# A change to a kernel

A Trainium2 kernel in raw Bass. Each change is traced through the code before it is run; then its result is given, and at the end why.

## The inputs

From the reference program:

~~~python
kernel_name = 'mk_perceiver_d1_seqx_r4_97f606'
~~~

The reference program's inputs, by name, type and shape:

~~~text
x: float32 [1, 128, 256]
ctx_1024: float32 [1, 12544, 256]
L0_xattn_Wq: float32 [256, 256]
L0_xattn_bq: float32 [256]
L0_xattn_Wk: float32 [256, 256]
L0_xattn_bk: float32 [256]
L0_xattn_Wv: float32 [256, 256]
L0_xattn_bv: float32 [256]
L0_xattn_Wo: float32 [256, 256]
L0_xattn_bo: float32 [256]
L0_attn_in_proj_w: float32 [1024, 256]
L0_attn_in_proj_b: float32 [1024]
L0_attn_conv_w: float32 [512, 1, 4]
L0_attn_conv_b: float32 [512]
L0_attn_dt_w: float32 [512, 512]
L0_attn_dt_b: float32 [512]
L0_attn_b_w: float32 [512, 512]
L0_attn_c_w: float32 [512, 512]
L0_attn_A_log: float32 [512]
L0_attn_D_param: float32 [512]
L0_attn_out_w: float32 [256, 512]
L0_attn_out_b: float32 [256]
L0_ffn_W_exp: float32 [256, 1024]
L0_ffn_b_exp: float32 [1024]
L0_ffn_up_weights: float32 [10, 512, 2, 2]
L0_ffn_up_bias: float32 [1024]
L0_ffn_down_weights: float32 [10, 512, 2, 2]
L0_ffn_W_con: float32 [1024, 256]
L0_ffn_b_con: float32 [256]
L0_ffn_down_bias: float32 [256]
~~~

## The kernel

This version passes the check below. Parts that the changes do not touch are left out, as marked.

~~~python
from contextlib import ExitStack
import concourse.bass as bass
from concourse import mybir
F32 = mybir.dt.float32
F32R = mybir.dt.float32r
ALU = mybir.AluOpType
ACT = mybir.ActivationFunctionType
AX_X = mybir.AxisListType.X
P = 128
D = 256
DC = D // P
NQ = 128
NK = 12544
H = 16
DH = D // H
TK = 128
CT = 2
CK = TK * CT
NCH = NK // CK
GP = 4
VW = 32
STACK = 3
K_COPIES = 2 * GP
ONE_ROW = 32 * STACK
INNER = 512
IC = INNER // P
TAPS = 4
HID = 1024
HC = HID // P
STAGES = 10
LN_EPS = 1e-5
assert NCH * CK == NK and NCH % 2 == 1 and H * DH == D and 4 * 32 == P
def perceiver_block(nc: bass.Bass, A):
    with ExitStack() as ctx:
        def sb(name, shape, dt=F32):
            return ctx.enter_context(nc.sbuf_tensor(name, shape, dt))
        def pb(name, shape, dt=F32):
            return ctx.enter_context(nc.psum_tensor(name, shape, dt))
        def sem(name):
            return ctx.enter_context(nc.semaphore(name))
        ident = sb("ident", [P, P])
        side = sb("side", [P, 2])
        x_tok = sb("x_tok", [P, D])
# ... lines 44 to 51 left out
        wo = sb("wo", [P, DC, D])
# ... lines 53 to 57 left out
        bk = sb("bk", [P, 2])
        bv2 = sb("bv2", [P, CT, D])
        bo = sb("bo", [P, D])
# ... lines 61 to 63 left out
        q_stack = sb("q_stack", [P, 2, GP, 2, NQ], F32R)
        raw = [sb(f"raw{i}", [P, DC, CK]) for i in range(2)]
        c_hi = [sb(f"c_hi{i}", [P, DC, CK], F32R) for i in range(2)]
        c_lo = [sb(f"c_lo{i}", [P, DC, CK], F32R) for i in range(2)]
        k_hi = [sb(f"k_hi{i}", [P, 2, CK], F32R) for i in range(2)]
        k_stack = [sb(f"k_stack{i}", [P, 2, GP, CK], F32R) for i in range(2)]
        v_sb = [sb(f"v_sb{i}", [P, CT, H, VW]) for i in range(2)]
        probs = [sb(f"probs{i}", [P, 8, NQ]) for i in range(4)]
        mx = sb("mx", [P, H])
        neg_max = sb("neg_max", [H, NQ], F32R)
        acc_sb = sb("acc_sb", [P, 4, NQ])
        r_sum = sb("r_sum", [P, H])
        attn = sb("attn", [P, D])
        attn_T = sb("attn_T", [P, DC, NQ])
        x1 = sb("x1", [P, D])
        in_w = sb("in_w", [P, DC, 2 * INNER])
        in_b = sb("in_b", [P, 2 * IC])
        conv_w = sb("conv_w", [P, IC, TAPS])
        conv_b = sb("conv_b", [P, IC])
# ... lines 83 to 110 left out
        acc = pb("acc", [P, 4, NQ])
        scores = [pb(f"scores{i}", [P, 2 * 512]) for i in range(2)]
        k_ps = [pb(f"k_ps{i}", [P, 2, CK]) for i in range(2)]
        v_ps = pb("v_ps", [P, CT, D])
        x_in, consts_in, wq_in, wk_in, wv_in, wo_in, mixer_in, ffn_in = (sem(n) for n in (
            "x_in", "consts_in", "wq_in", "wk_in", "wv_in", "wo_in", "mixer_in", "ffn_in"))
        raw_in = [sem("raw_in0"), sem("raw_in1")]
        stacked = [sem("stacked0"), sem("stacked1")]
        wk_split, wv_split = sem("wk_split"), sem("wv_split")
        split_hi, split = sem("split_hi"), sem("split")
        k_done, v_done = sem("k_done"), sem("v_done")
        k_hi_done, k_lo_done = sem("k_hi_done"), sem("k_lo_done")
        v_ready = sem("v_ready")
        scored, exped, weighed = sem("scored"), sem("exped"), sem("weighed")
        pool_const = sem("pool_const")
# ... lines 126 to 128 left out
        max_scored, max_read, max_turned, shift_ready, shift_in = (sem(n) for n in (
            "max_scored", "max_read", "max_turned", "shift_ready", "shift_in"))
        acc_copied, acc_turned, attn_ready, attn_turned, attn_T_ready, wo_done, x1_ready = (sem(n) for n in (
            "acc_copied", "acc_turned", "attn_ready", "attn_turned", "attn_T_ready", "wo_done", "x1_ready"))
# ... lines 133 to 138 left out
            sem(n) for n in ("y_ready", "out_proj_done", "h_done", "h_ready", "gelu_ready", "con_done",
                             "y_out_ready", "out_written"))
        stage_in = [sem("stage_in0"), sem("stage_in1")]
        butterfly = sem("butterfly")
        rows_in = sem("rows_in")
        butterflies_done = sem("butterflies_done")
        e_turned, e_copied = sem("e_turned"), sem("e_copied")
        dve_step, act_step = sem("dve_step"), sem("act_step")
        def row_on_all(name):
            return A[name].partition_broadcast(P)
        def per_channel(tile, n, width):
            return tile[:, 0:n].unsqueeze(2).broadcast_to([P, n, width])
        block = ctx.enter_context(nc.Block())
        LAST = NCH - 1
        class Chunk:
            def __init__(self, c, par, nth, number=None):
                self.c, self.par, self.nth, self.number = c, par, nth, number
            def later(self, n):
                return Chunk(self.c + n, (self.par + n) % 2, self.nth + (n + self.par) // 2,
                             None if self.number is None else self.number + n)
            def has(self, n):
                return self.number is None or self.number + n <= LAST
        def peeled(c):
            return Chunk(c, c % 2, c // 2 + 1, c)
        def over_chunks(eng, step):
            step(peeled(0))
            with eng.Fori(0, (NCH - 5) // 2) as n:
                step(Chunk(2 * n + 1, 1, n + 1))
                step(Chunk(2 * n + 2, 0, n + 2))
            for c in range(NCH - 4, NCH):
                step(peeled(c))
        def wait_from(eng, s, value, k, first):
            if k.number is None or k.number >= first:
                eng.wait_ge(s, value)
        @block.sync
        def _(sp):
            def load_context(k):
                wait_from(sp, split, k.c - 1, k, 2)
                sp.dma_start(raw[k.par][:, :, :],
                             A["ctx"][bass.ds(k.c, 1), :, :, :].rearrange("c p k n -> (c p) k n")
                             ).then_inc(raw_in[k.par], 16)
            def stack_k(k):
                sp.wait_ge(k_hi_done, k.c + 1)
                wait_from(sp, scored, 4 * k.c - 4, k, 2)
                for r in range(2):
                    for j in range(GP):
                        sp.dma_start(k_stack[k.par][32 * r:32 * r + 32, :, j, :].bitcast(F32),
                                     k_hi[k.par][32 * j:32 * j + 32, :, :].bitcast(F32)).then_inc(stacked[k.par], 16)
            sp.dma_start(x_tok[:, :], A["x"][0]).then_inc(x_in, 16)
            sp.dma_start(ident[:, :], A["ident"]).then_inc(consts_in, 16)
            sp.dma_start(wk[:, :, :], A["wk"]).then_inc(wk_in, 16)
            load_context(peeled(0))
            sp.dma_start(bk[:, :], A["bk"]).then_inc(wk_in, 16)
            sp.dma_start(side[:, :], A["side"]).then_inc(consts_in, 16)
            sp.dma_start(wq[:, :, :], A["wq"]).then_inc(wq_in, 16)
            sp.dma_start(bq[:, :], A["bq"]).then_inc(wq_in, 16)
            load_context(peeled(1))
            sp.dma_start(wv[:, :, :], A["wv"]).then_inc(wv_in, 16)
            for t in range(CT):
                sp.dma_start(bv2[:, t, :], row_on_all("bv")).then_inc(wv_in, 16)
            sp.wait_ge(q_ready, 4)
            for r, part in enumerate((q_hi, q_lo, q_hi)):
                for j in range(GP):
                    sp.dma_start(q_stack[32 * r:32 * r + 32, :, j, :, :].bitcast(F32),
                                 part[32 * j:32 * j + 32, :, :, :].bitcast(F32)).then_inc(q_stacked, 16)
            stack_k(peeled(0))
            stack_k(peeled(1))
            load_context(peeled(2))
            load_context(peeled(3))
            sp.dma_start(wo[:, :, :], A["wo"]).then_inc(wo_in, 16)
            sp.dma_start(bo[:, :], row_on_all("bo")).then_inc(wo_in, 16)
            for to, name in ((in_w, "in_w"), (dt_w, "dt_w"), (b_w, "b_w"), (c_w, "c_w"),
                             (out_w, "out_w"), (conv_w, "conv_w")):
                sp.dma_start(to[:, :, :], A[name]).then_inc(mixer_in, 16)
            for to, name in ((in_b, "in_b"), (conv_b, "conv_b"), (dt_b, "dt_b"), (a_log, "a_log"),
                             (d_par, "d_par")):
                sp.dma_start(to[:, :], A[name]).then_inc(mixer_in, 16)
            sp.dma_start(out_b[:, :], row_on_all("out_b")).then_inc(mixer_in, 16)
            sp.dma_start(up_bias[:, :], A["up_bias"]).then_inc(ffn_in, 16)
            sp.dma_start(out_bias[:, 0, :], row_on_all("b_con")).then_inc(ffn_in, 16)
            sp.dma_start(out_bias[:, 1, :], row_on_all("down_bias")).then_inc(ffn_in, 16)
            sp.wait_ge(shift_ready, 1)
            sp.dma_start(q_stack[ONE_ROW:ONE_ROW + 1, :, :, :, :].rearrange("o g j s q -> o (g j s q)")
                         .bitcast(F32), neg_max[:, :].bitcast(F32)).then_inc(shift_in, 16)
            def step(k):
                if k.has(4):
                    load_context(k.later(4))
                if k.has(2):
                    stack_k(k.later(2))
            over_chunks(sp, step)
            sp.wait_ge(y_out_ready, 1)
            sp.dma_start(A["out"][0], y_out[:, :]).then_inc(out_written, 16)
            sp.wait_ge(out_written, 16)
        @block.tensor
        def _(pe):
            def project_k(k):
                pe.wait_ge(split, k.c + 1)
                wait_from(pe, k_lo_done, k.c - 1, k, 2)
                terms = ((wk_hi, c_hi), (wk_lo, c_hi), (wk_hi, c_lo))
                for g in range(2):
                    n = 0
                    for w, c in terms:
                        for kc in range(DC):
                            last = pe.matmul(k_ps[k.par][:, g, :], w[:, kc, g * P:(g + 1) * P],
                                             c[k.par][:, kc, :], start=(n == 0), stop=(n == 5))
                            n += 1
                last.then_inc(k_done, 1)
            def project_v(k):
                pe.wait_ge(split, k.c + 1)
                wait_from(pe, v_ready, k.c, k, 1)
                terms = ((c_hi, wv_hi), (c_hi, wv_lo), (c_lo, wv_hi))
                for t in range(CT):
                    n = 0
                    for c, w in terms:
                        for kc in range(DC):
                            last = pe.matmul(v_ps[:, t, :], c[k.par][:, kc, t * TK:(t + 1) * TK],
                                             w[:, kc, :], start=(n == 0), stop=(n == 5))
                            n += 1
                last.then_inc(v_done, 1)
            def score(k, i):
                t, g = i // 2, i % 2
                if i == 0:
                    pe.wait_ge(stacked[k.par], 16 * K_COPIES * k.nth)
                    pe.wait_ge(k_lo_done, k.c + 1)
                for j in range(GP):
                    last = pe.matmul(scores[i % 2][:, j * 2 * NQ:(j + 1) * 2 * NQ],
                                     k_stack[k.par][:, g, j, t * TK:(t + 1) * TK],
                                     q_stack[:, g, j, :, :], start=True, stop=True)
                last.then_inc(scored, 1)
            def weigh(k, i, begin=False):
                t, g = i // 2, i % 2
                for h in range(8):
                    last = pe.matmul(acc[32 * (h % 4):32 * (h % 4) + VW, 2 * g + h // 4, :],
                                     v_sb[k.par][:, t, 8 * g + h, :], probs[i][:, h, :],
                                     start=(begin and h < 4), stop=False, skip_group_check=True)
                last.then_inc(weighed, 1)
            def turn(to, src, n, rows=P):
                return pe.transpose(to, src, ident[0:rows, 0:rows])
            pe.wait_ge(wk_split, 1)
            project_k(peeled(0))
            pe.wait_ge(consts_in, 32)
            def turn_normed(nth, to):
                pe.wait_ge(xn_ready, nth)
                for kc in range(DC):
                    last = pe.transpose(to[:, kc * NQ:(kc + 1) * NQ], xn_tok[:, kc * P:(kc + 1) * P],
                                        ident[:, :])
                last.then_inc(xn_turned, 1)
                pe.wait_ge(xn_T_ready, nth)
            turn_normed(1, scores[0])
            pe.wait_ge(wq_in, 32)
# ... lines 289 to 294 left out
            project_v(peeled(0))
            project_k(peeled(1))
            pe.wait_ge(q_stacked, 16 * STACK * GP)
            pe.wait_ge(pool_const, 1)
            pe.wait_ge(stacked[0], 16 * K_COPIES)
            pe.wait_ge(k_lo_done, 1)
            for b in range(4):
                if b >= 2:
                    pe.wait_ge(max_read, b - 1)
                for i in range(4):
                    last = pe.matmul(scores[b % 2][:, i * CK:(i + 1) * CK],
                                     q_stack[:, b // 2, 2 * (b % 2) + i // 2, i % 2, :],
                                     k_stack[0][:, b // 2, 2 * (b % 2) + i // 2, :], start=True, stop=True)
                last.then_inc(max_scored, 1)
            pe.wait_ge(max_read, 4)
            pe.transpose(acc[0:H, 0, :], mx[:, :], ident[:, :]).then_inc(max_turned, 1)
            pe.wait_ge(shift_in, 16)
            def step(k):
                if k.has(1):
                    project_v(k.later(1))
                for i in range(4):
                    if k.number != 0 or i >= 2:
                        pe.wait_ge(exped, 4 * k.c + i - 1)
                    score(k, i)
                    if i < 2:
                        if k.number != 0:
                            weigh(k.later(1), i + 2)
                    else:
                        if i == 2:
                            pe.wait_ge(v_ready, k.c + 1)
                        weigh(k, i - 2, begin=(k.number == 0 and i == 2))
                    if i == 1 and k.has(2):
                        project_k(k.later(2))
            over_chunks(pe, step)
            for i in (2, 3):
                pe.wait_ge(exped, 4 * LAST + i + 1)
                weigh(peeled(LAST), i)
            pe.wait_ge(acc_copied, 1)
            for b in range(4):
                last = pe.transpose(scores[0][:, b * P:(b + 1) * P], acc_sb[:, b, :], ident[:, :])
            last.then_inc(acc_turned, 1)
            pe.wait_ge(attn_ready, 1)
            for kc in range(DC):
                last = pe.transpose(scores[1][:, kc * NQ:(kc + 1) * NQ], attn[:, kc * P:(kc + 1) * P],
                                    ident[:, :])
            last.then_inc(attn_turned, 1)
            pe.wait_ge(attn_T_ready, 1)
            pe.wait_ge(wo_in, 32)
            for kc in range(DC):
                last = pe.matmul(v_ps[:, 0, :], attn_T[:, kc, :], wo[:, kc, :],
                                 start=(kc == 0), stop=(kc == DC - 1))
            last.then_inc(wo_done, 1)
            turn_normed(2, scores[1])
            pe.wait_ge(mixer_in, 16 * 12)
            for e in range(2 * IC):
# ... lines 350 to 390 left out
            last.then_inc(con_done, 1)
        @block.scalar
        def _(act):
            def k_high(k):
                act.wait_ge(k_done, k.c + 1)
                wait_from(act, stacked[k.par], 16 * K_COPIES * (k.nth - 1), k, 2)
                for g in range(2):
                    last = act.activation(k_hi[k.par][:, g, :], k_ps[k.par][:, g, :], ACT.Identity,
                                          bias=bk[:, g:g + 1])
                last.then_inc(k_hi_done, 1)
            def root(nth):
                act.wait_ge(var_ready, nth)
                act.activation(std[:, :], var[:, :], ACT.Sqrt).then_inc(std_ready, 1)
            root(1)
            act.wait_ge(wk_in, 32)
            k_high(peeled(0))
            k_high(peeled(1))
            act.wait_ge(max_turned, 1)
            act.activation(neg_max[:, :], acc[0:H, 0, :], ACT.Copy, scale=-1.0).then_inc(shift_ready, 1)
            def step(k):
                for i in range(4):
                    act.wait_ge(scored, 4 * k.c + i + 1)
                    if k.number != 0:
                        act.wait_ge(weighed, 4 * k.c + i - 3)
                    act.activation(probs[i][:, :, :].rearrange("p h q -> p (h q)"), scores[i % 2][:, :],
                                   ACT.Exp, scale=DH ** -0.5).then_inc(exped, 1)
                    if i == 1 and k.has(2):
                        k_high(k.later(2))
            over_chunks(act, step)
            act.wait_ge(weighed, 4 * NCH)
            act.activation(acc_sb[:, :, :], acc[:, :, :], ACT.Copy).then_inc(acc_copied, 1)
            root(2)
            act.wait_ge(mixer_in, 16 * 12)
            act.activation(neg_a[:, :], a_log[:, :], ACT.Exp).then_inc(act_step, 1)
            act.wait_ge(act_step, 1)
            act.activation(neg_a[:, :], neg_a[:, :], ACT.Copy, scale=-1.0).then_inc(neg_a_ready, 1)
            act.wait_ge(in_done_z, 1)
            for e in range(IC):
# ... lines 429 to 431 left out
            act.wait_ge(z_ready, 1)
            act.activation(z_exp[:, :, :], z[:, :, :], ACT.Exp, scale=-1.0).then_inc(z_exped, 1)
            act.wait_ge(conv_ready, 1)
            act.activation(c_exp[:, :, :], conv[:, :, :], ACT.Exp, scale=-1.0).then_inc(conv_exped, 1)
# ... lines 436 to 444 left out
            act.activation(c_t[:, :, :].rearrange("p e n -> p (e n)"),
                           v_ps[:, :, :].rearrange("p t n -> p (t n)"), ACT.Tanh).then_inc(c_ready, 1)
            act.wait_ge(act_step, 2)
            act.activation(dt_e[:, :, :], dt_e[:, :, :], ACT.Ln, bias=1.0).then_inc(dt_log, 1)
            act.wait_ge(dt_arg, 1)
            act.activation(decay[:, :, :], dt_x[:, :, :], ACT.Exp).then_inc(decay_ready, 1)
            root(3)
            act.wait_ge(h_ready, 1)
            act.activation(gelu[:, :, :], h_pre[:, :, :], ACT.Gelu).then_inc(gelu_ready, 1)
        @block.vector
        def _(dve):
            steps = [0]
            def chain(ins):
                steps[0] += 1
                ins.then_inc(dve_step, 1)
                dve.wait_ge(dve_step, steps[0])
            def split_weights(hi, lo, w):
                chain(dve.tensor_copy(hi[:, :, :], w[:, :, :]))
                return dve.tensor_tensor(lo[:, :, :], w[:, :, :], hi[:, :, :], ALU.subtract)
            def split_context(k):
                dve.wait_ge(raw_in[k.par], 16 * k.nth)
                if k.number is None or k.number >= 2:
                    dve.wait_ge(k_done, k.c - 1)
                    dve.wait_ge(v_done, k.c - 1)
                dve.tensor_copy(c_hi[k.par][:, :, :], raw[k.par][:, :, :]).then_inc(split_hi, 1)
                dve.wait_ge(split_hi, k.c + 1)
                dve.tensor_tensor(c_lo[k.par][:, :, :], raw[k.par][:, :, :], c_hi[k.par][:, :, :],
                                  ALU.subtract).then_inc(split, 1)
            def k_low(k):
                dve.wait_ge(k_hi_done, k.c + 1)
                wait_from(dve, scored, 4 * k.c - 4, k, 2)
                for g in range(2):
                    for j in range(GP):
                        pair = slice(32 * j, 32 * j + 32)
                        last = dve.scalar_tensor_tensor(
                            out=k_stack[k.par][64:96, g, j, :], in0=k_ps[k.par][pair, g, :],
                            scalar=bk[pair, g:g + 1], in1=k_hi[k.par][pair, g, :],
                            op0=ALU.add, op1=ALU.subtract)
                last.then_inc(k_lo_done, 1)
            def v_out(k):
                dve.wait_ge(v_done, k.c + 1)
                wait_from(dve, weighed, 4 * k.c - 4, k, 2)
                dve.tensor_tensor(v_sb[k.par][:, :, :, 0:DH].rearrange("p t h d -> p (t h) d"),
                                  v_ps[:, :, :].rearrange("p t (h d) -> p (t h) d", d=DH),
                                  bv2[:, :, :].rearrange("p t (h d) -> p (t h) d", d=DH),
                                  ALU.add).then_inc(v_ready, 1)
            def layer_norm(src, nth, ps):
                chain(dve.bn_stats(stats[:, :], src[:, :]))
                chain(dve.bn_aggr(mv[:, :], stats[:, :]))
                dve.tensor_scalar(var[:, :], mv[:, 1:2], LN_EPS, None, ALU.add).then_inc(var_ready, 1)
                dve.wait_ge(std_ready, nth)
                chain(dve.reciprocal(rstd[:, :], std[:, :]))
                chain(dve.scalar_tensor_tensor(out=newton[:, :], in0=rstd[:, :], scalar=var[:, 0:1],
                                               in1=rstd[:, :], op0=ALU.mult, op1=ALU.mult))
                chain(dve.tensor_scalar(newton[:, :], newton[:, :], -0.5, 1.5, ALU.mult, ALU.add))
                chain(dve.tensor_tensor(rstd[:, :], rstd[:, :], newton[:, :], ALU.mult))
                dve.tensor_scalar(xn_tok[:, :], src[:, :], mv[:, 0:1], rstd[:, 0:1],
                                  ALU.subtract, ALU.mult).then_inc(xn_ready, 1)
                dve.wait_ge(xn_turned, nth)
                dve.tensor_copy(xn_T[:, :, :], ps[:, 0:DC * NQ].rearrange("p (k n) -> p k n", k=DC)
                                ).then_inc(xn_T_ready, 1)
# ... lines 506 to 520 left out
            for s in range(2):
                dve.scalar_tensor_tensor(out=q_lo[:, :, s, :], in0=q_T[:, :, :], scalar=side[:, s:s + 1],
                                         in1=q_hi[:, :, s, :], op0=ALU.mult,
                                         op1=ALU.subtract).then_inc(q_ready, 1)
            dve.wait_ge(wv_in, 48)
            split_weights(wv_hi, wv_lo, wv).then_inc(wv_split, 1)
# ... lines 527 to 530 left out
            split_context(peeled(2))
            for b in range(4):
                dve.wait_ge(max_scored, b + 1)
                dve.tensor_reduce(mx[:, 4 * b:4 * b + 4],
                                  scores[b % 2][:, :].rearrange("p (h n) -> p h n", h=4), AX_X,
                                  ALU.max).then_inc(max_read, 1)
            def step(k):
                if k.has(1):
                    v_out(k.later(1))
                if k.has(3):
                    split_context(k.later(3))
                if k.has(2):
                    k_low(k.later(2))
            over_chunks(dve, step)
            dve.wait_ge(wo_in, 32)
            chain(dve.tensor_tensor(x1[:, :], x_tok[:, :], bo[:, :], ALU.add))
            dve.wait_ge(acc_turned, 1)
            heads = scores[0][:, 0:512].rearrange("p (h c) -> p h c", c=VW)
            chain(dve.reciprocal(r_sum[:, :], heads[:, :, DH]))
            dve.tensor_tensor(attn[:, :].rearrange("p (h d) -> p h d", d=DH), heads[:, :, 0:DH],
                              per_channel(r_sum, H, DH), ALU.mult).then_inc(attn_ready, 1)
            dve.wait_ge(attn_turned, 1)
            dve.tensor_copy(attn_T[:, :, :], scores[1][:, 0:DC * NQ].rearrange("p (k n) -> p k n", k=DC)
                            ).then_inc(attn_T_ready, 1)
            dve.wait_ge(wo_done, 1)
            chain(dve.tensor_tensor(x1[:, :], x1[:, :], v_ps[:, 0, :], ALU.add))
            layer_norm(x1, 2, scores[1])
            dve.wait_ge(mixer_in, 16 * 12)
            chain(dve.tensor_tensor(x2[:, :], x1[:, :], out_b[:, :], ALU.add))
            dve.wait_ge(in_done_x, 1)
            dve.wait_ge(in_done_z, 1)
            dve.wait_ge(pool_const, 1)
            chain(dve.tensor_tensor(xb[:, :, TAPS - 1:], scores[0][:, 0:512].rearrange("p (e n) -> p e n", e=IC),
                                    per_channel(in_b, IC, NQ), ALU.add))
# ... lines 565 to 626 left out
            def chain(ins):
                steps[0] += 1
                ins.then_inc(butterfly, 1)
                pool.wait_ge(butterfly, steps[0])
# ... lines 631 to 648 left out
            def load_stage(n):
                name, row, _, _ = plan[n]
                pool.dma_start(stage_w[n % 2][:, :, :].rearrange("p a n -> p (a n)"),
                               A[name][row].partition_broadcast(P)).then_inc(stage_in[n % 2], 16)
# ... lines 653 to 672 left out
def kernel(**inputs):
# ... lines 674 to 678 left out
    def rows(w):
        return np.ascontiguousarray(w.reshape(-1, P, w.shape[1]).transpose(1, 0, 2))
    def cols(b):
        return np.ascontiguousarray(b.reshape(-1, P).T)
    def stages(w, down):
        out = []
        for s in range(STAGES):
            v = w[s].reshape(HID // 2 ** (s + 1), 2 ** s, 2, 2)
            v = v.transpose(3, 0, 2, 1) if down else v.transpose(2, 0, 3, 1)
            out.append(v.reshape(2 * HID))
        return np.stack(out[::-1] if down else out)
    ctx = get["ctx_1024"][0]
# ... lines 691 to 714 left out
    A = {k: nc.dram_tensor(k + "_dram", a.shape, F32, kind="ExternalInput").ap() for k, a in arrays.items()}
    A["out"] = nc.dram_tensor("out_dram", (1, NQ, D), F32, kind="ExternalOutput").ap()
# ... lines 717 to 720 left out
~~~

## The check

Each version is built for the chip and then run in the instruction-level simulator with its race detector on. The run must end, and the outputs must be finite and agree with the reference within bounds. A version can fail by a data race, a semaphore race, a deadlock, NaN or inf, wrong values, a read of memory that it has not written, or a refusal by the build. The simulator fills memory that was never written with NaN and refuses most reads of bytes that still belong to an earlier tile.

## Change 1, to the kernel above

~~~diff
--- before.py
+++ after.py
@@ -29,6 +29,7 @@
 HC = HID // P
 STAGES = 10
 LN_EPS = 1e-5
+SUM_LIMIT = 1e30
 assert NCH * CK == NK and NCH % 2 == 1 and H * DH == D and 4 * 32 == P
 def perceiver_block(nc: bass.Bass, A):
     with ExitStack() as ctx:
@@ -75,7 +76,12 @@
         r_sum = sb("r_sum", [P, H])
         attn = sb("attn", [P, D])
         attn_T = sb("attn_T", [P, DC, NQ])
+        x_bo = sb("x_bo", [P, D])
         x1 = sb("x1", [P, D])
+        ok = sb("ok", [P, H])
+        ok_row = sb("ok_row", [P, 1])
+        ok_all = sb("ok_all", [1, 1])
+        ok_flag = sb("ok_flag", [1, 1], mybir.dt.int32)
         in_w = sb("in_w", [P, DC, 2 * INNER])
         in_b = sb("in_b", [P, 2 * IC])
         conv_w = sb("conv_w", [P, IC, TAPS])
@@ -139,6 +145,13 @@
             sem(n) for n in ("y_ready", "out_proj_done", "h_done", "h_ready", "gelu_ready", "con_done",
                              "y_out_ready", "out_written"))
         stage_in = [sem("stage_in0"), sem("stage_in1")]
+        ok_ready, ok_turned, ok_known = sem("ok_ready"), sem("ok_turned"), sem("ok_known")
+        (g_raw, g_hi, g_split, g_k, g_k_hi, g_k_copied, g_k_lo, g_scored, g_read, g_v, g_v_ready, g_exped,
+         g_weighed, g_turned, g_shift, g_shift_in, g_zeroed, g_acc_copied, g_acc_turned, g_attn,
+         g_attn_turned, g_attn_T, g_wo_done, g_x1) = (sem("g_" + n) for n in (
+             "raw", "hi", "split", "k", "k_hi", "k_copied", "k_lo", "scored", "read", "v", "v_ready", "exped",
+             "weighed", "turned", "shift", "shift_in", "zeroed", "acc_copied", "acc_turned", "attn",
+             "attn_turned", "attn_T", "wo_done", "x1"))
         butterfly = sem("butterfly")
         rows_in = sem("rows_in")
         butterflies_done = sem("butterflies_done")
@@ -170,6 +183,13 @@
         def wait_from(eng, s, value, k, first):
             if k.number is None or k.number >= first:
                 eng.wait_ge(s, value)
+        def unless_ok(eng, general):
+            eng.wait_ge(ok_known, 1)
+            good = eng.value_load(ok_flag[0:1, 0:1], min_val=0, max_val=1)
+            with eng.If(good == 0):
+                general()
+            with eng.Else():
+                eng.nop()
         @block.sync
         def _(sp):
             def load_context(k):
@@ -177,13 +197,18 @@
                 sp.dma_start(raw[k.par][:, :, :],
                              A["ctx"][bass.ds(k.c, 1), :, :, :].rearrange("c p k n -> (c p) k n")
                              ).then_inc(raw_in[k.par], 16)
+            def copy_k_hi(par, copied):
+                for r in range(2):
+                    for j in range(GP):
+                        sp.dma_start(k_stack[par][32 * r:32 * r + 32, :, j, :].bitcast(F32),
+                                     k_hi[par][32 * j:32 * j + 32, :, :].bitcast(F32)).then_inc(copied, 16)
+            def load_shift(landed):
+                sp.dma_start(q_stack[ONE_ROW:ONE_ROW + 1, :, :, :, :].rearrange("o g j s q -> o (g j s q)")
+                             .bitcast(F32), neg_max[:, :].bitcast(F32)).then_inc(landed, 16)
             def stack_k(k):
                 sp.wait_ge(k_hi_done, k.c + 1)
                 wait_from(sp, scored, 4 * k.c - 4, k, 2)
-                for r in range(2):
-                    for j in range(GP):
-                        sp.dma_start(k_stack[k.par][32 * r:32 * r + 32, :, j, :].bitcast(F32),
-                                     k_hi[k.par][32 * j:32 * j + 32, :, :].bitcast(F32)).then_inc(stacked[k.par], 16)
+                copy_k_hi(k.par, stacked[k.par])
             sp.dma_start(x_tok[:, :], A["x"][0]).then_inc(x_in, 16)
             sp.dma_start(ident[:, :], A["ident"]).then_inc(consts_in, 16)
             sp.dma_start(wk[:, :, :], A["wk"]).then_inc(wk_in, 16)
@@ -218,62 +243,106 @@
             sp.dma_start(out_bias[:, 0, :], row_on_all("b_con")).then_inc(ffn_in, 16)
             sp.dma_start(out_bias[:, 1, :], row_on_all("down_bias")).then_inc(ffn_in, 16)
             sp.wait_ge(shift_ready, 1)
-            sp.dma_start(q_stack[ONE_ROW:ONE_ROW + 1, :, :, :, :].rearrange("o g j s q -> o (g j s q)")
-                         .bitcast(F32), neg_max[:, :].bitcast(F32)).then_inc(shift_in, 16)
+            load_shift(shift_in)
             def step(k):
                 if k.has(4):
                     load_context(k.later(4))
                 if k.has(2):
                     stack_k(k.later(2))
             over_chunks(sp, step)
+            def general():
+                def feed(n, nth):
+                    sp.dma_start(raw[0][:, :, :],
+                                 A["ctx"][bass.ds(n, 1), :, :, :].rearrange("c p k n -> (c p) k n")
+                                 ).then_inc(g_raw, 16)
+                    sp.wait_ge(g_k_hi, nth)
+                    copy_k_hi(0, g_k_copied)
+                with sp.Fori(0, NCH) as n:
+                    feed(n, n + 1)
+                    sp.wait_ge(g_read, 4 * n + 4)
+                sp.wait_ge(g_shift, 1)
+                load_shift(g_shift_in)
+                with sp.Fori(0, NCH) as n:
+                    feed(n, n + (NCH + 1))
+                    sp.wait_ge(g_weighed, 4 * n + 4)
+            unless_ok(sp, general)
             sp.wait_ge(y_out_ready, 1)
             sp.dma_start(A["out"][0], y_out[:, :]).then_inc(out_written, 16)
             sp.wait_ge(out_written, 16)
         @block.tensor
         def _(pe):
-            def project_k(k):
-                pe.wait_ge(split, k.c + 1)
-                wait_from(pe, k_lo_done, k.c - 1, k, 2)
+            def times_wk(par):
                 terms = ((wk_hi, c_hi), (wk_lo, c_hi), (wk_hi, c_lo))
                 for g in range(2):
                     n = 0
                     for w, c in terms:
                         for kc in range(DC):
-                            last = pe.matmul(k_ps[k.par][:, g, :], w[:, kc, g * P:(g + 1) * P],
-                                             c[k.par][:, kc, :], start=(n == 0), stop=(n == 5))
+                            last = pe.matmul(k_ps[par][:, g, :], w[:, kc, g * P:(g + 1) * P],
+                                             c[par][:, kc, :], start=(n == 0), stop=(n == 5))
                             n += 1
-                last.then_inc(k_done, 1)
-            def project_v(k):
+                return last
+            def project_k(k):
                 pe.wait_ge(split, k.c + 1)
-                wait_from(pe, v_ready, k.c, k, 1)
+                wait_from(pe, k_lo_done, k.c - 1, k, 2)
+                times_wk(k.par).then_inc(k_done, 1)
+            def times_wv(par):
                 terms = ((c_hi, wv_hi), (c_hi, wv_lo), (c_lo, wv_hi))
                 for t in range(CT):
                     n = 0
                     for c, w in terms:
                         for kc in range(DC):
-                            last = pe.matmul(v_ps[:, t, :], c[k.par][:, kc, t * TK:(t + 1) * TK],
+                            last = pe.matmul(v_ps[:, t, :], c[par][:, kc, t * TK:(t + 1) * TK],
                                              w[:, kc, :], start=(n == 0), stop=(n == 5))
                             n += 1
-                last.then_inc(v_done, 1)
+                return last
+            def project_v(k):
+                pe.wait_ge(split, k.c + 1)
+                wait_from(pe, v_ready, k.c, k, 1)
+                times_wv(k.par).then_inc(v_done, 1)
+            def times_q(par, i):
+                t, g = i // 2, i % 2
+                for j in range(GP):
+                    last = pe.matmul(scores[i % 2][:, j * 2 * NQ:(j + 1) * 2 * NQ],
+                                     k_stack[par][:, g, j, t * TK:(t + 1) * TK],
+                                     q_stack[:, g, j, :, :], start=True, stop=True)
+                return last
             def score(k, i):
-                t, g = i // 2, i % 2
                 if i == 0:
                     pe.wait_ge(stacked[k.par], 16 * K_COPIES * k.nth)
                     pe.wait_ge(k_lo_done, k.c + 1)
-                for j in range(GP):
-                    last = pe.matmul(scores[i % 2][:, j * 2 * NQ:(j + 1) * 2 * NQ],
-                                     k_stack[k.par][:, g, j, t * TK:(t + 1) * TK],
-                                     q_stack[:, g, j, :, :], start=True, stop=True)
-                last.then_inc(scored, 1)
-            def weigh(k, i, begin=False):
+                times_q(k.par, i).then_inc(scored, 1)
+            def times_probs(par, i, begin=False):
                 t, g = i // 2, i % 2
                 for h in range(8):
                     last = pe.matmul(acc[32 * (h % 4):32 * (h % 4) + VW, 2 * g + h // 4, :],
-                                     v_sb[k.par][:, t, 8 * g + h, :], probs[i][:, h, :],
+                                     v_sb[par][:, t, 8 * g + h, :], probs[i][:, h, :],
                                      start=(begin and h < 4), stop=False, skip_group_check=True)
-                last.then_inc(weighed, 1)
-            def turn(to, src, n, rows=P):
-                return pe.transpose(to, src, ident[0:rows, 0:rows])
+                return last
+            def weigh(k, i, begin=False):
+                times_probs(k.par, i, begin).then_inc(weighed, 1)
+            def scores_by_query(b):
+                for i in range(4):
+                    g, j, s = b // 2, 2 * (b % 2) + i // 2, i % 2
+                    last = pe.matmul(scores[b % 2][:, i * CK:(i + 1) * CK], q_stack[0:ONE_ROW, g, j, s, :],
+                                     k_stack[0][0:ONE_ROW, g, j, :], start=True, stop=True)
+                return last
+            def out_attention(copied, turned, ready, a_turned, a_ready, done, between=lambda: None):
+                pe.wait_ge(copied, 1)
+                for b in range(4):
+                    last = pe.transpose(scores[0][:, b * P:(b + 1) * P], acc_sb[:, b, :], ident[:, :])
+                last.then_inc(turned, 1)
+                pe.wait_ge(ready, 1)
+                for kc in range(DC):
+                    last = pe.transpose(scores[1][:, kc * NQ:(kc + 1) * NQ], attn[:, kc * P:(kc + 1) * P],
+                                        ident[:, :])
+                last.then_inc(a_turned, 1)
+                between()
+                pe.wait_ge(a_ready, 1)
+                pe.wait_ge(wo_in, 32)
+                for kc in range(DC):
+                    last = pe.matmul(v_ps[:, 0, :], attn_T[:, kc, :], wo[:, kc, :],
+                                     start=(kc == 0), stop=(kc == DC - 1))
+                last.then_inc(done, 1)
             pe.wait_ge(wk_split, 1)
             project_k(peeled(0))
             pe.wait_ge(consts_in, 32)
@@ -295,20 +364,16 @@
             project_v(peeled(0))
             project_k(peeled(1))
             pe.wait_ge(q_stacked, 16 * STACK * GP)
-            pe.wait_ge(pool_const, 1)
             pe.wait_ge(stacked[0], 16 * K_COPIES)
             pe.wait_ge(k_lo_done, 1)
             for b in range(4):
                 if b >= 2:
                     pe.wait_ge(max_read, b - 1)
-                for i in range(4):
-                    last = pe.matmul(scores[b % 2][:, i * CK:(i + 1) * CK],
-                                     q_stack[:, b // 2, 2 * (b % 2) + i // 2, i % 2, :],
-                                     k_stack[0][:, b // 2, 2 * (b % 2) + i // 2, :], start=True, stop=True)
-                last.then_inc(max_scored, 1)
+                scores_by_query(b).then_inc(max_scored, 1)
             pe.wait_ge(max_read, 4)
             pe.transpose(acc[0:H, 0, :], mx[:, :], ident[:, :]).then_inc(max_turned, 1)
             pe.wait_ge(shift_in, 16)
+            pe.wait_ge(pool_const, 1)
             def step(k):
                 if k.has(1):
                     project_v(k.later(1))
@@ -329,21 +394,37 @@
             for i in (2, 3):
                 pe.wait_ge(exped, 4 * LAST + i + 1)
                 weigh(peeled(LAST), i)
-            pe.wait_ge(acc_copied, 1)
-            for b in range(4):
-                last = pe.transpose(scores[0][:, b * P:(b + 1) * P], acc_sb[:, b, :], ident[:, :])
-            last.then_inc(acc_turned, 1)
-            pe.wait_ge(attn_ready, 1)
-            for kc in range(DC):
-                last = pe.transpose(scores[1][:, kc * NQ:(kc + 1) * NQ], attn[:, kc * P:(kc + 1) * P],
-                                    ident[:, :])
-            last.then_inc(attn_turned, 1)
-            pe.wait_ge(attn_T_ready, 1)
-            pe.wait_ge(wo_in, 32)
-            for kc in range(DC):
-                last = pe.matmul(v_ps[:, 0, :], attn_T[:, kc, :], wo[:, kc, :],
-                                 start=(kc == 0), stop=(kc == DC - 1))
-            last.then_inc(wo_done, 1)
+            def turn_ok():
+                pe.wait_ge(ok_ready, 1)
+                pe.transpose(scores[1][0:1, 512:512 + P], ok_row[:, :], ident[:, :]).then_inc(ok_turned, 1)
+            out_attention(acc_copied, acc_turned, attn_ready, attn_turned, attn_T_ready, wo_done, turn_ok)
+            def general():
+                with pe.Fori(0, NCH) as n:
+                    pe.wait_ge(g_split, n + 1)
+                    times_wk(0).then_inc(g_k, 1)
+                    pe.wait_ge(g_k_copied, 16 * K_COPIES * n + 16 * K_COPIES)
+                    pe.wait_ge(g_k_lo, n + 1)
+                    for b in range(4):
+                        if b >= 2:
+                            pe.wait_ge(g_read, 4 * n + (b - 1))
+                        scores_by_query(b).then_inc(g_scored, 1)
+                pe.wait_ge(g_read, 4 * NCH)
+                pe.transpose(acc[0:H, 0, :], mx[:, :], ident[:, :]).then_inc(g_turned, 1)
+                pe.wait_ge(g_shift_in, 16)
+                pe.wait_ge(g_zeroed, 1)
+                with pe.Fori(0, NCH) as n:
+                    pe.wait_ge(g_split, n + (NCH + 1))
+                    times_wk(0).then_inc(g_k, 1)
+                    times_wv(0).then_inc(g_v, 1)
+                    pe.wait_ge(g_k_copied, 16 * K_COPIES * n + 16 * K_COPIES * (NCH + 1))
+                    pe.wait_ge(g_k_lo, n + (NCH + 1))
+                    pe.wait_ge(g_v_ready, n + 1)
+                    for i in range(4):
+                        times_q(0, i).then_inc(g_scored, 1)
+                        pe.wait_ge(g_exped, 4 * n + (i + 1))
+                        times_probs(0, i).then_inc(g_weighed, 1)
+                out_attention(g_acc_copied, g_acc_turned, g_attn, g_attn_turned, g_attn_T, g_wo_done)
+            unless_ok(pe, general)
             turn_normed(2, scores[1])
             pe.wait_ge(mixer_in, 16 * 12)
             for e in range(2 * IC):
@@ -391,13 +472,20 @@
             last.then_inc(con_done, 1)
         @block.scalar
         def _(act):
+            def round_k(par):
+                for g in range(2):
+                    last = act.activation(k_hi[par][:, g, :], k_ps[par][:, g, :], ACT.Identity,
+                                          bias=bk[:, g:g + 1])
+                return last
             def k_high(k):
                 act.wait_ge(k_done, k.c + 1)
                 wait_from(act, stacked[k.par], 16 * K_COPIES * (k.nth - 1), k, 2)
-                for g in range(2):
-                    last = act.activation(k_hi[k.par][:, g, :], k_ps[k.par][:, g, :], ACT.Identity,
-                                          bias=bk[:, g:g + 1])
-                last.then_inc(k_hi_done, 1)
+                round_k(k.par).then_inc(k_hi_done, 1)
+            def exp_scores(i):
+                return act.activation(probs[i][:, :, :].rearrange("p h q -> p (h q)"), scores[i % 2][:, :],
+                                      ACT.Exp, scale=DH ** -0.5)
+            def negate_maxima():
+                return act.activation(neg_max[:, :], acc[0:H, 0, :], ACT.Copy, scale=-1.0)
             def root(nth):
                 act.wait_ge(var_ready, nth)
                 act.activation(std[:, :], var[:, :], ACT.Sqrt).then_inc(std_ready, 1)
@@ -406,19 +494,33 @@
             k_high(peeled(0))
             k_high(peeled(1))
             act.wait_ge(max_turned, 1)
-            act.activation(neg_max[:, :], acc[0:H, 0, :], ACT.Copy, scale=-1.0).then_inc(shift_ready, 1)
+            negate_maxima().then_inc(shift_ready, 1)
             def step(k):
                 for i in range(4):
                     act.wait_ge(scored, 4 * k.c + i + 1)
                     if k.number != 0:
                         act.wait_ge(weighed, 4 * k.c + i - 3)
-                    act.activation(probs[i][:, :, :].rearrange("p h q -> p (h q)"), scores[i % 2][:, :],
-                                   ACT.Exp, scale=DH ** -0.5).then_inc(exped, 1)
+                    exp_scores(i).then_inc(exped, 1)
                     if i == 1 and k.has(2):
                         k_high(k.later(2))
             over_chunks(act, step)
             act.wait_ge(weighed, 4 * NCH)
             act.activation(acc_sb[:, :, :], acc[:, :, :], ACT.Copy).then_inc(acc_copied, 1)
+            def general():
+                with act.Fori(0, NCH) as n:
+                    act.wait_ge(g_k, n + 1)
+                    round_k(0).then_inc(g_k_hi, 1)
+                act.wait_ge(g_turned, 1)
+                negate_maxima().then_inc(g_shift, 1)
+                with act.Fori(0, NCH) as n:
+                    act.wait_ge(g_k, n + (NCH + 1))
+                    round_k(0).then_inc(g_k_hi, 1)
+                    for i in range(4):
+                        act.wait_ge(g_scored, 4 * n + (4 * NCH + i + 1))
+                        exp_scores(i).then_inc(g_exped, 1)
+                act.wait_ge(g_weighed, 4 * NCH)
+                act.activation(acc_sb[:, :, :], acc[:, :, :], ACT.Copy).then_inc(g_acc_copied, 1)
+            unless_ok(act, general)
             root(2)
             act.wait_ge(mixer_in, 16 * 12)
             act.activation(neg_a[:, :], a_log[:, :], ACT.Exp).then_inc(act_step, 1)
@@ -461,33 +563,43 @@
             def split_weights(hi, lo, w):
                 chain(dve.tensor_copy(hi[:, :, :], w[:, :, :]))
                 return dve.tensor_tensor(lo[:, :, :], w[:, :, :], hi[:, :, :], ALU.subtract)
+            def high_context(par):
+                return dve.tensor_copy(c_hi[par][:, :, :], raw[par][:, :, :])
+            def low_context(par):
+                return dve.tensor_tensor(c_lo[par][:, :, :], raw[par][:, :, :], c_hi[par][:, :, :],
+                                         ALU.subtract)
             def split_context(k):
                 dve.wait_ge(raw_in[k.par], 16 * k.nth)
                 if k.number is None or k.number >= 2:
                     dve.wait_ge(k_done, k.c - 1)
                     dve.wait_ge(v_done, k.c - 1)
-                dve.tensor_copy(c_hi[k.par][:, :, :], raw[k.par][:, :, :]).then_inc(split_hi, 1)
+                high_context(k.par).then_inc(split_hi, 1)
                 dve.wait_ge(split_hi, k.c + 1)
-                dve.tensor_tensor(c_lo[k.par][:, :, :], raw[k.par][:, :, :], c_hi[k.par][:, :, :],
-                                  ALU.subtract).then_inc(split, 1)
-            def k_low(k):
-                dve.wait_ge(k_hi_done, k.c + 1)
-                wait_from(dve, scored, 4 * k.c - 4, k, 2)
+                low_context(k.par).then_inc(split, 1)
+            def rest_of_k(par):
                 for g in range(2):
                     for j in range(GP):
                         pair = slice(32 * j, 32 * j + 32)
                         last = dve.scalar_tensor_tensor(
-                            out=k_stack[k.par][64:96, g, j, :], in0=k_ps[k.par][pair, g, :],
-                            scalar=bk[pair, g:g + 1], in1=k_hi[k.par][pair, g, :],
+                            out=k_stack[par][64:96, g, j, :], in0=k_ps[par][pair, g, :],
+                            scalar=bk[pair, g:g + 1], in1=k_hi[par][pair, g, :],
                             op0=ALU.add, op1=ALU.subtract)
-                last.then_inc(k_lo_done, 1)
+                return last
+            def k_low(k):
+                dve.wait_ge(k_hi_done, k.c + 1)
+                wait_from(dve, scored, 4 * k.c - 4, k, 2)
+                rest_of_k(k.par).then_inc(k_lo_done, 1)
+            def add_bv(par):
+                return dve.tensor_tensor(v_sb[par][:, :, :, 0:DH].rearrange("p t h d -> p (t h) d"),
+                                         v_ps[:, :, :].rearrange("p t (h d) -> p (t h) d", d=DH),
+                                         bv2[:, :, :].rearrange("p t (h d) -> p (t h) d", d=DH), ALU.add)
             def v_out(k):
                 dve.wait_ge(v_done, k.c + 1)
                 wait_from(dve, weighed, 4 * k.c - 4, k, 2)
-                dve.tensor_tensor(v_sb[k.par][:, :, :, 0:DH].rearrange("p t h d -> p (t h) d"),
-                                  v_ps[:, :, :].rearrange("p t (h d) -> p (t h) d", d=DH),
-                                  bv2[:, :, :].rearrange("p t (h d) -> p (t h) d", d=DH),
-                                  ALU.add).then_inc(v_ready, 1)
+                add_bv(k.par).then_inc(v_ready, 1)
+            def chunk_maxima(b, to):
+                return dve.tensor_reduce(to[:, 4 * b:4 * b + 4],
+                                         scores[b % 2][:, :].rearrange("p (h n) -> p h n", h=4), AX_X, ALU.max)
             def layer_norm(src, nth, ps):
                 chain(dve.bn_stats(stats[:, :], src[:, :]))
                 chain(dve.bn_aggr(mv[:, :], stats[:, :]))
@@ -531,9 +643,7 @@
             split_context(peeled(2))
             for b in range(4):
                 dve.wait_ge(max_scored, b + 1)
-                dve.tensor_reduce(mx[:, 4 * b:4 * b + 4],
-                                  scores[b % 2][:, :].rearrange("p (h n) -> p h n", h=4), AX_X,
-                                  ALU.max).then_inc(max_read, 1)
+                chunk_maxima(b, mx).then_inc(max_read, 1)
             def step(k):
                 if k.has(1):
                     v_out(k.later(1))
@@ -543,17 +653,53 @@
                     k_low(k.later(2))
             over_chunks(dve, step)
             dve.wait_ge(wo_in, 32)
-            chain(dve.tensor_tensor(x1[:, :], x_tok[:, :], bo[:, :], ALU.add))
-            dve.wait_ge(acc_turned, 1)
+            chain(dve.tensor_tensor(x_bo[:, :], x_tok[:, :], bo[:, :], ALU.add))
             heads = scores[0][:, 0:512].rearrange("p (h c) -> p h c", c=VW)
-            chain(dve.reciprocal(r_sum[:, :], heads[:, :, DH]))
-            dve.tensor_tensor(attn[:, :].rearrange("p (h d) -> p h d", d=DH), heads[:, :, 0:DH],
-                              per_channel(r_sum, H, DH), ALU.mult).then_inc(attn_ready, 1)
-            dve.wait_ge(attn_turned, 1)
-            dve.tensor_copy(attn_T[:, :, :], scores[1][:, 0:DC * NQ].rearrange("p (k n) -> p k n", k=DC)
-                            ).then_inc(attn_T_ready, 1)
-            dve.wait_ge(wo_done, 1)
-            chain(dve.tensor_tensor(x1[:, :], x1[:, :], v_ps[:, 0, :], ALU.add))
+            def out_attention(turned, ready, a_turned, a_ready, done, between=lambda: None):
+                dve.wait_ge(turned, 1)
+                chain(dve.reciprocal(r_sum[:, :], heads[:, :, DH]))
+                dve.tensor_tensor(attn[:, :].rearrange("p (h d) -> p h d", d=DH), heads[:, :, 0:DH],
+                                  per_channel(r_sum, H, DH), ALU.mult).then_inc(ready, 1)
+                between()
+                dve.wait_ge(a_turned, 1)
+                dve.tensor_copy(attn_T[:, :, :], scores[1][:, 0:DC * NQ].rearrange("p (k n) -> p k n", k=DC)
+                                ).then_inc(a_ready, 1)
+                dve.wait_ge(done, 1)
+                chain(dve.tensor_tensor(x1[:, :], x_bo[:, :], v_ps[:, 0, :], ALU.add))
+            def check_sums():
+                chain(dve.tensor_scalar(ok[:, :], heads[:, :, DH], SUM_LIMIT, None, ALU.is_le))
+                dve.tensor_reduce(ok_row[:, :], ok[:, :], AX_X, ALU.min).then_inc(ok_ready, 1)
+                dve.wait_ge(ok_turned, 1)
+                chain(dve.tensor_reduce(ok_all[:, :], scores[1][0:1, 512:512 + P], AX_X, ALU.min))
+                dve.tensor_copy(ok_flag[:, :], ok_all[:, :]).then_inc(ok_known, 1)
+            out_attention(acc_turned, attn_ready, attn_turned, attn_T_ready, wo_done, check_sums)
+            def general():
+                def split_next(nth):
+                    dve.wait_ge(g_raw, 16 * nth)
+                    high_context(0).then_inc(g_hi, 1)
+                    dve.wait_ge(g_hi, nth)
+                    low_context(0).then_inc(g_split, 1)
+                with dve.Fori(0, NCH) as n:
+                    split_next(n + 1)
+                    dve.wait_ge(g_k_hi, n + 1)
+                    rest_of_k(0).then_inc(g_k_lo, 1)
+                    for b in range(4):
+                        dve.wait_ge(g_scored, 4 * n + (b + 1))
+                        chunk_maxima(b, ok).then_inc(g_x1, 1)
+                        dve.wait_ge(g_x1, 4 * n + (b + 1))
+                        dve.tensor_tensor(mx[:, 4 * b:4 * b + 4], mx[:, 4 * b:4 * b + 4],
+                                          ok[:, 4 * b:4 * b + 4], ALU.max).then_inc(g_read, 1)
+                dve.wait_ge(g_shift, 1)
+                dve.memset(acc[:, :, :], 0.0).then_inc(g_zeroed, 1)
+                with dve.Fori(0, NCH) as n:
+                    split_next(n + (NCH + 1))
+                    dve.wait_ge(g_k_hi, n + (NCH + 1))
+                    rest_of_k(0).then_inc(g_k_lo, 1)
+                    dve.wait_ge(g_v, n + 1)
+                    add_bv(0).then_inc(g_v_ready, 1)
+                    dve.wait_ge(g_weighed, 4 * n + 4)
+                out_attention(g_acc_turned, g_attn, g_attn_turned, g_attn_T, g_wo_done)
+            unless_ok(dve, general)
             layer_norm(x1, 2, scores[1])
             dve.wait_ge(mixer_in, 16 * 12)
             chain(dve.tensor_tensor(x2[:, :], x1[:, :], out_b[:, :], ALU.add))
~~~

### Trace

1. Hunks in order.
 - `SUM_LIMIT` is added.
 - New SBUF: `x_bo`, `ok`, `ok_row`, `ok_all`, `ok_flag`.
 - New semaphores: `ok_ready`, `ok_turned`, `ok_known` and 24 `g_*`.
 - New `unless_ok`: wait, register load, `If(good == 0)`, `Else` with a nop.
 - SP: `copy_k_hi` and `load_shift` are factored out, and a general branch is added.
 - PE: helpers are factored out, the maxima matmuls use rows `0:ONE_ROW`, and the `pool_const` wait moves behind `shift_in`. A transpose to `scores[1][0:1, 512:640]` and a general branch are added.
 - ACT: helpers and a general branch.
 - DVE: helpers, `x_bo` replaces the first use of `x1`, and `check_sums` and a general branch are added.

2. New buffers. Bytes per partition are 1024 for `x_bo`, 64 for `ok` and 4 each for the three others, so growth is about 1.1 KiB. The total cannot be formed because allocations are left out. `x_bo` is written by a chained add before `out_attention` reads it. `x1` is first written as `x_bo + v_ps[:, 0, :]`, ahead of `layer_norm(x1, 2, ...)`. Names and order agree.

3. SP helpers. `copy_k_hi(k.par, stacked[k.par])` issues 2 x 4 = 8 DMAs, 128 increments per chunk, against `16 * K_COPIES * k.nth` = 128 at nth 1 and 256 at nth 2. This matches. `load_shift(shift_in)` gives 16 for the wait on 16.

4. PE helpers. `times_wk`, `times_wv`, `times_q` and `times_probs` keep the operands and start flags of the old loops. For b=3, `scores_by_query` gives g=1 and j=2,2,3,3 with s=0,1,0,1, the same columns as before. Rows 0:96 of both operands match. Row 96 only carries the shift, which is not yet loaded at that point, so the maxima need only the three product bands.

5. The moved wait. Does `load_shift` still follow the constants? Before, PE passed `pe.wait_ge(pool_const, 1)` ahead of the maxima. The chain `max_scored`, `max_read`, `max_turned`, `shift_ready` therefore carried that order to the DMA into row 96. Now the wait stands behind `pe.wait_ge(shift_in, 16)`, and no printed SP or ACT wait names `pool_const`. Row 96 was read by the old maxima matmuls before the shift arrived, so some instruction had initialised it. If that is the Pool engine, its write and the DMA write of row 96 are unordered. The initialising lines are left out, as are some DVE lines that might wait on `pool_const`. This stays an open race candidate.

6. The later readers. `score` reads all 128 rows, and it comes after `shift_in` and `pool_const`. The `v_sb` constant columns read by `weigh` are behind the same wait, so the readers themselves are covered.

7. `out_attention` on the ordinary path.
 - PE transposes `acc_sb` into `scores[0]` columns 0:512 and increments `acc_turned`. DVE takes the reciprocal through `chain`, writes `attn` and increments `attn_ready`.
 - DVE then reads `heads` for `ok`, chained, and reduces it to `ok_row`. PE meanwhile transposes `attn` to `scores[1]` columns 0:256, another bank, so there is no conflict with the read of `scores[0]`.

8. `turn_ok`. Column 512 times 4 bytes is 2048, so the output lies in the second bank of `scores[1]`. ACT's last read there is closed by `pe.wait_ge(exped, 4 * LAST + i + 1)` with i=3. The `ok_row` read waits for `ok_ready`, and DVE reads the result after `ok_turned`. DVE copies `scores[1]` columns 0:256 only after that, while PE waits for `a_ready`. The input [128,1] and output [1,128] suit `ident`. No bank clash appears.

9. The flag. `ok` holds 1.0 or 0.0, the minima are chained, and `ok_flag` becomes int32 1 when every sum is at most 1e30. Each engine waits `ok_known >= 1` before its load, and nothing rewrites the flag. The value stays in the declared 0..1. The Trainium skill does not say anything against such a register load.

10. Which branch runs? The shift is the maximum over chunk 0's 256 keys. A sum above 1e30 over 12544 keys would need a scaled score about 60 above that maximum. Since the earlier version passes with the same shift, its sums are finite. Inputs drawn in the ordinary way would give `good == 1`, so the else arm with its nop runs. The inputs are not printed, so this is a strong expectation, not proof.

11. What does building the untaken arm leave behind? `general()` is called in Python whichever way the chip branches. DVE's `general` ends in `out_attention(g_acc_turned, ...)`. That function contains `chain(dve.reciprocal(...))` and `chain(dve.tensor_tensor(x1...))`. Each `chain` executes `steps[0] += 1` at build time, while the matching `ins.then_inc(dve_step, 1)` is inside the `If` arm. Let S be the count before `unless_ok(dve, general)`. At run time `dve_step` is S, and after the build of the arm `steps[0]` is S+2.

12. The next chained instruction is `chain(dve.bn_stats(stats[:, :], src[:, :]))` in `layer_norm(x1, 2, scores[1])`. It sets `steps[0]` to S+3, its increment raises `dve_step` to S+1, and `dve.wait_ge(dve_step, S+3)` follows. The else arm is `eng.nop()` with no increment. `dve_step` is incremented by DVE's `chain`, and DVE itself is stopped. The Pool `chain` uses `butterfly`, so it does not help. Could the arithmetic close if the general arm ran? Yes, both increments would then happen. On the good path they do not.

13. What the stop takes with it. `xn_ready` never reaches 2, so PE waits in `turn_normed(2, scores[1])`. `var_ready` 2 never comes, so ACT waits in `root(2)`. SP waits on `y_out_ready`. The kernel cannot end.

14. The general arm, briefly. Its other counts use `g_*` semaphores, so they leave nothing in the later waits. `root` and PE use literal targets. Two passes of 49 chunks give `g_split` 1..98 and `g_scored` 4..392, and the offsets agree. Only `dve_step` carries a build-time counter across the branch.

15. Weighing. The DVE stop follows from printed lines on every schedule with the flag set. The row 96 race of step 5 would be met earlier in time, but it depends on left-out initialisation and waits. The forecast is a hang at the first chained DVE instruction after the conditional, with the unordered shift DMA as the main alternative.

Verdict before the run: it deadlocks (chance of passing: 4 in 100).

### Result

The version failed with a data race.

~~~text
RaceCondition: Single-core race (core 0)
WRITE(q_stack) without proper synchronization with prior op WRITE(q_stack) which is Pool instruction #7, but this WRITE is only synchronized with Pool instructions through #4. The current op is SDMA packets on HWDGE queue of SP (qSPDynamicHW) engines 0,1,2,3,4,5,6,7,8,9,10,11,12,13,14,15 (#59 on engine 0).
Prior Instruction I-2004 :  PL Memset wait:S[butterfly]>=2 out=[dt.float32@q_stack_set+196608:[[2048, 32], [1, 2048]]] mode=Const constant=0  update:S[butterfly]++1
Current Instruction I-117 :  SP DMACopy wait:S[shift_ready]>=1 out=[dt.float32@q_stack_set+196608:[[2048, 1], [128, 16], [1, 128]]] in=[dt.float32@neg_max_set:[[128, 16], [1, 1], [1, 128]]] queue=qSPDynamicHW mode=Copy oob_is_err=True cce_op=AluOpType.bypass single_packet=False ant_dge_precooked=False  update:S[shift_in]+=16
~~~

## Trying a fix

Step 5: I-2004, Pool #7, zeroes `q_stack` row 96 onward; I-117, `load_shift(shift_in)`, is ordered only through Pool #4. SP needs `pool_const`; waiting there keeps the maxima independent of Pool. Steps 11 and 12 found the hidden `dve_step` stop; the arm's chains need `g_x1`.

~~~diff
--- before.py
+++ after.py
@@ -244,4 +244,5 @@
             sp.dma_start(out_bias[:, 1, :], row_on_all("down_bias")).then_inc(ffn_in, 16)
             sp.wait_ge(shift_ready, 1)
+            sp.wait_ge(pool_const, 1)
             load_shift(shift_in)
             def step(k):
@@ -656,5 +657,5 @@
             chain(dve.tensor_tensor(x_bo[:, :], x_tok[:, :], bo[:, :], ALU.add))
             heads = scores[0][:, 0:512].rearrange("p (h c) -> p h c", c=VW)
-            def out_attention(turned, ready, a_turned, a_ready, done, between=lambda: None):
+            def out_attention(turned, ready, a_turned, a_ready, done, between=lambda: None, chain=chain):
                 dve.wait_ge(turned, 1)
                 chain(dve.reciprocal(r_sum[:, :], heads[:, :, DH]))
@@ -699,5 +700,10 @@
                     add_bv(0).then_inc(g_v_ready, 1)
                     dve.wait_ge(g_weighed, 4 * n + 4)
-                out_attention(g_acc_turned, g_attn, g_attn_turned, g_attn_T, g_wo_done)
+                g_steps = [4 * NCH]
+                def g_chain(ins):
+                    g_steps[0] += 1
+                    ins.then_inc(g_x1, 1)
+                    dve.wait_ge(g_x1, g_steps[0])
+                out_attention(g_acc_turned, g_attn, g_attn_turned, g_attn_T, g_wo_done, chain=g_chain)
             unless_ok(dve, general)
             layer_norm(x1, 2, scores[1])
~~~

The SP wait puts the row 96 DMA after the constants that `pool_const` announces; likely this includes the memset, since the old PE wait sufficed. In the general arm `g_x1` stands at 4 * NCH after the first loop, so its two chains wait for 197 and 198, and `dve_step` stays equal to `steps[0]` on either path. No buffer or semaphore is added. What remains is a fault in the conditional code or in left-out lines. Chance of passing: 86 in 100.

The patched version passed the check.

The pass confirms that `sp.wait_ge(pool_const, 1)` orders the shift DMA behind the memset, which rested on left-out Pool lines. It cures the race; the patched version was not run on a chip. The `g_chain` hunks were not tested alone, and the run does not show which arm ran. The maxima stay free of the Pool wait, though SP's queue now has one. Moving PE's wait back would also mend the race.

## Why change 1 failed

The deciding rule comes from the message: two writes of the same bytes from different engines or queues, here Pool's memset and SP's DMA, need a synchronisation chain. Before the change PE passed `pe.wait_ge(pool_const, 1)` ahead of the maxima matmuls, and the chain that step 5 lists carried that order to SP's DMA.

A chip could be harmed: the Trainium skill's architecture overview says engines run in parallel and unsynchronised access to the same memory is a real hazard. A late memset would zero the shift. The memset probably finishes early, but nothing ensures it; not run.

The trace in hindsight. Step 5 found the exact pair but left it as a "race candidate". Step 15 ranked it below the hang while admitting it "would be met earlier in time". The printed code allowed more. The stacking DMAs fill only rows 0 to 95, and the old matmuls read all 128 rows before the shift arrived. The moved wait names `pool_const`, which pointed to Pool as the likely initialiser of the rest. None of the printed steps between the removed wait and `load_shift` supplied another order.

The arithmetic of steps 11 and 12 holds for the good path. That hang was not run, because the race came first. The patched version does not have it: `g_chain` counts the arm's two steps on `g_x1` from `4 * NCH`, and the common path keeps the default `chain` on `dve_step`.

To carry over. When a wait is moved later because its own engine's next reads no longer need it, follow the semaphore chains that started behind it and check each read or write on other engines and queues that relied on it, such as a DMA over memset rows.
